# A change to a kernel

A Trainium2 kernel in raw Bass. Each change is traced through the code before it is run; then its result is given, and at the end why.

## The inputs

From the reference program:

~~~python
kernel_name = 'mk_perceiver_d2_seqx_r8_9b854c'
~~~

The reference program's inputs, by name, type and shape:

~~~text
x: float32 [128, 32, 128]
ctx_1024: float32 [128, 257, 128]
mask_1x1xSxS2_fk0: float32 [1, 1, 32, 257]
mask_BxS2_bk0: bool [128, 257]
L0_attn_w_qkv: float32 [128, 3072]
L0_attn_w_out: float32 [1024, 128]
L0_attn_b_out: float32 [128]
L0_ffn_ln1_weight: float32 [128]
L0_ffn_ln1_bias: float32 [128]
L0_ffn_ln2_weight: float32 [128]
L0_ffn_ln2_bias: float32 [128]
L0_ffn_qkv_weight: float32 [192, 128]
L0_ffn_proj_weight: float32 [128, 128]
L0_ffn_router_weight: float32 [128, 8]
L0_ffn_moe_w1: float32 [8, 128, 256]
L0_ffn_moe_w2: float32 [8, 256, 128]
L1_xattn_Wq: float32 [128, 128]
L1_xattn_Wk: float32 [128, 128]
L1_xattn_Wv: float32 [128, 128]
L1_xattn_Wo: float32 [128, 128]
L1_attn_norm_w: float32 [128]
L1_attn_Wq: float32 [128, 1024]
L1_attn_Wkv: float32 [128, 1024]
L1_attn_Wout: float32 [512, 128]
L1_attn_q_gamma: float32 [16, 64]
L1_attn_k_gamma: float32 [8, 64]
L1_ffn_w1s: float32 [128, 512]
L1_ffn_w2s: float32 [128, 512]
L1_ffn_w3s: float32 [512, 128]
L1_ffn_W1: float32 [8, 128, 512]
L1_ffn_W2: float32 [8, 128, 512]
L1_ffn_W3: float32 [8, 512, 128]
L1_ffn_Wg: float32 [128, 8]
~~~

## The kernel

This version passes the check below. Parts that the changes do not touch are left out, as marked.

~~~python
from contextlib import ExitStack
import numpy as np
import concourse.bass as bass
from concourse import mybir
ALU = mybir.AluOpType
ACT = mybir.ActivationFunctionType
F32 = mybir.dt.float32
U8 = mybir.dt.uint8
U32 = mybir.dt.uint32
AX = mybir.AxisListType.X
P = 128
B, S, D = 128, 32, 128
NT = B * S // P
# ... lines 14 to 19 left out
ST = NT + 8
# ... lines 21 to 23 left out
def steps(eng, n, body, ways=2):
    assert (n - 4) % ways == 0
    for t in range(3):
        body(t, t % ways, t == 0, False)
    with eng.Fori(0, (n - 4) // ways) as i:
        for w in range(ways):
            body(ways * i + 3 + w, (3 + w) % ways, False, False)
    body(n - 1, (n - 1) % ways, False, True)
# ... lines 32 to 35 left out
def wait_apart(eng, sem, value):
    wait(eng, sem, value)
    if not isinstance(value, int):
        eng.wait_ge(sem, 1)
def ts(t, w):
    return bass.ds(t * w, w)
# ... lines 42 to 58 left out
def residual_tile(dve, k, t, add, chain, done, late=1):
# ... lines 60 to 94 left out
def stage_ctx_glu(nc, k, x, ident, ctxN, ctx_last, ahead):
    NC, LAST = 2, J - 1
    JF = NC * P
    with ExitStack() as ctx:
        def sb(name, shape, dt=F32):
            return ctx.enter_context(nc.sbuf_tensor("glu_" + name, shape, dt))
        sems, scope = [], ExitStack()
        def sem(name):
            sems.append(scope.enter_context(nc.semaphore("glu_" + name)))
            return sems[-1]
        WAYS = 4
# ... lines 106 to 115 left out
        FIRST = WAYS
        GROUPS = ((0, FIRST), (4, 12), (12, 22), (22, 32))
        dve_waited, pool_waited = sem("dve_waited"), sem("pool_waited")
# ... lines 119 to 128 left out
        turned = sem("x_transposed")
# ... lines 130 to 143 left out
        def _(sp):
            clear_stale(sp, k)
            def load(t, slot):
                sp.dma_start(cN[slot][:, :, :], ctxN[t]).then_inc(landed[slot], 16)
# ... lines 148 to 150 left out
            def load_x(g):
                lo, hi = GROUPS[g]
# ... lines 153 to 183 left out
            def transpose(t, slot):
                pe.wait_ge(normed, t + 1)
                wait(pe, xt_ready, t)
                pe.transpose(pX[:, 0:P], xn[slot % 2][:, :], k.ident[:, :]).then_inc(turned, 1)
# ... lines 188 to 219 left out
            def body(t, slot):
                nxt, second = after(t, slot, 1), after(t, slot, 2)
                if isinstance(t, int) and t == 0:
                    pe.wait_ge(ident_landed, 16)
                    pe.wait_ge(lasts_landed, 16)
                    pe.transpose(pG[:, 0:P], lN[:, :], k.ident[:, :]).then_inc(lasts_turned, 1)
                    for b in range(BT):
                        ctx_transpose(t, slot, b)
                    transpose(t, slot)
                    transpose(*nxt)
                    h(t, slot)
                if nxt:
                    for b in range(BT):
                        ctx_transpose(*nxt, b)
                if not (isinstance(t, int) and t == 0):
                    y(t - 1, (slot - 1) % WAYS)
                g_transpose(t, slot)
                if nxt:
                    h(*nxt)
                if second:
                    transpose(*second)
# ... lines 241 to 260 left out
            def body(t, slot):
                nxt, second = after(t, slot, 1), after(t, slot, 2)
                if isinstance(t, int) and t == 0:
                    act.wait_ge(lasts_turned, 1)
                    act.activation(lT[:, :], pG[:, 0:P], ACT.Copy).then_inc(lasts_copied, 1)
                    ctx_copy(t, slot, 0)
                    ctx_copy(t, slot, 2)
                    copy(t, slot)
                    copy(*nxt)
                    gelu(t, slot)
                if nxt:
                    ctx_copy(*nxt, 0)
                    ctx_copy(*nxt, 2)
                g_copy(t, slot)
                if nxt:
                    gelu(*nxt)
                if second:
                    copy(*second)
# ... lines 279 to 358 left out
            def body(t, slot):
                nxt, fourth = after(t, slot, 1), after(t, slot, FIRST)
                if isinstance(t, int) and t == 0:
                    for n in range(FIRST):
                        deviation(n, n)
                    pool.wait_ge(lasts_copied, 1)
                    put_last(t, slot)
                if nxt:
                    put_last(*nxt)
                if fourth:
                    deviation(*fourth)
# ... lines 370 to 374 left out
def stage_linear_attention(nc, k, w, wo, bo, ahead):
    H, DH = 16, 64
    HALF = 8
    W = HALF * DH
    NC = W // P
    SCALE = DH ** -0.5
    with ExitStack() as ctx:
        def sb(name, shape, dt=F32):
            return ctx.enter_context(nc.sbuf_tensor("lin_" + name, shape, dt))
        sems, scope = [], ExitStack()
        def sem(name):
            sems.append(scope.enter_context(nc.semaphore("lin_" + name)))
            return sems[-1]
# ... lines 388 to 411 left out
        turned = sem("x_transposed")
# ... lines 413 to 420 left out
        x_kept, pool_waited = sem("x_kept"), sem("pool_waited")
# ... lines 422 to 438 left out
        def _(pe):
# ... lines 440 to 454 left out
            def wv_transpose():
                for c in range(2 * NC):
                    pe.transpose(pZ[c // NC][:, c % NC * P:(c % NC + 1) * P],
                                 w[:, 2, c // NC, c % NC * P:(c % NC + 1) * P], k.ident[:, :]).then_inc(wv_turned, 1)
# ... lines 459 to 472 left out
            def a(t, h):
# ... lines 474 to 478 left out
                pe.sem_inc(pe_waited, 1)
# ... lines 480 to 488 left out
            def z(t, slot, h):
# ... lines 490 to 493 left out
                pe.sem_inc(pe_waited, 1)
# ... lines 495 to 508 left out
            def body(t, slot, first, last):
# ... lines 510 to 512 left out
                for h in range(2):
                    before = (t, 0) if h else (t - 1, 1)
# ... lines 515 to 544 left out
        def _(act):
            def x_copy(t, slot):
                act.wait_ge(turned, t + 1)
# ... lines 548 to 572 left out
            def body(t, slot, first, last):
                if first:
                    x_copy(t, slot)
                for h in range(2):
                    u = unit(t, h)
                    before = (t, 0) if h else (t - 1, 1)
# ... lines 579 to 600 left out
        def _(pool):
# ... lines 602 to 605 left out
            def body(t, slot, first, last):
                pool.wait_ge(normed, t + 1)
                pool.tensor_tensor(k.X[:, t, :], k.X[:, t, :], bo[:, :], ALU.add).then_inc(biased, 1)
                wait(pool, z_made, 2 * (t - 1))
                pool.sem_inc(pool_waited, 1)
                pool.tensor_copy(xk[slot][:, :], xn[slot][:, :]).then_inc(x_kept, 1)
                for h in range(2):
                    u = unit(t, h)
                    if h or not first:
                        k_norm(u - 1, 1 - h)
                    pool.wait_ge(qrec, u + 1)
                    wait(pool, qt_made, u - 1)
                    pool.tensor_tensor(qn[h][:, :, :], qs[h][:, :, :], spread(rq[h][:, :], DH),
                                       ALU.mult).then_inc(qnorm, 1)
                if last:
                    k_norm(unit(t, 1), 1)
            steps(pool, NT, body)
        @block.vector
        def _(dve):
            def norm(t, slot):
                wait(dve, turned, t - 1)
# ... lines 627 to 640 left out
            def body(t, slot, first, last):
# ... lines 642 to 674 left out
                if last:
                    k_sum(unit(t, 1), 1)
                    k_recip(unit(t, 1), 1)
                    aggregate(dve, k, added, 2 * NT - 4, 0, NT - 2)
# ... lines 679 to 685 stand in the diff
    CLAMP = 50.0
    SCALE = DH ** -0.5
    V1 = DH + 1
    with ExitStack() as ctx:
        def sb(name, shape, dt=F32):
            return ctx.enter_context(nc.sbuf_tensor("gqa_" + name, shape, dt))
        sems, scope = [], ExitStack()
        def sem(name):
            sems.append(scope.enter_context(nc.semaphore("gqa_" + name)))
            return sems[-1]
# ... lines 696 to 712 left out
        on = [sb(f"o_head{i}", [P, 2, 4, DH]) for i in range(2)]
# ... lines 714 to 722 left out
        normed, turned, xt_ready = sem("x_normed"), sem("x_transposed"), sem("xT_copied")
# ... lines 724 to 727 left out
        s_made, tanhed, exped, masked = sem("scores_made"), sem("tanh_done"), sem("exp_done"), sem("p_masked")
        pv_made, recip, onorm, osum = sem("pv_made"), sem("recip_done"), sem("o_normed"), sem("o_summed")
# ... lines 730 to 737 stand in the diff
            return (t - (n - h + 1) // 2, (h - n) % 2)
        def v_slot(t, h, slot, n):
            return 2 * ((slot + (n - h + 1) // 2) % 2) + (h - n) % 2
# ... lines 741 to 752 stand in the diff
            def x_transpose(t, slot):
                pe.wait_ge(normed, t + 1)
                pe.transpose(pKV[1][:, 0:P], xn[slot][:, :], k.ident[:, :]).then_inc(turned, 1)
            def q(t, slot, h):
# ... lines 757 to 763 left out
                pe.matmul(pQ[h][:, :], xT[slot][:, :], w_q[:, h, :], start=True, stop=True).then_inc(q_made, 1)
            def kv(t, slot, h, last):
                if h and not last:
                    pe.wait_ge(xt_ready, t + 2)
                pe.matmul(pKV[h][:, :], xT[slot][:, :], w_kv[:, h, :], start=True, stop=True).then_inc(kv_made, 1)
# ... lines 769 to 779 left out
            def scores(t, h):
# ... lines 781 to 784 left out
                pe.sem_inc(pe_waited, 1)
# ... lines 786 to 793 left out
            def pv(t, h, vs, tanhs):
# ... lines 795 to 797 left out
                for part in (1, 0):
                    if part == 0:
                        pe.wait_ge(tanhed, tanhs)
                    pe.sem_inc(pe_waited, 1)
# ... lines 802 to 856 left out
        def _(act):
            def x_copy(t, slot):
                act.wait_ge(turned, t + 1)
                wait(act, kv_made, 2 * (t - 2) + 2)
                act.activation(xT[slot][:, :], pKV[1][:, 0:P], ACT.Copy, scale=nw[:, 0:1]).then_inc(xt_ready, 1)
# ... lines 862 to 911 left out
        def _(pool):
# ... lines 913 to 920 left out
            def p_mask(t, h):
                u = unit(t, h)
                pool.wait_ge(exped, u + 1)
                wait(pool, pv_made, u - 1)
                pool.tensor_tensor(pm[h][:, :, :], ex[h][:, :, :], mask[:, :].unsqueeze(1).broadcast_to([P, H, S]),
# ... lines 926 to 932 stand in the diff
                    pool.wait_ge(const_set, 5)
                for h in range(2):
                    u = unit(t, h)
                    if not first and not (h == 0 and isinstance(t, int) and t < 2):
                        o_sum(*((t - 1, 1 - slot, 0) if h else (t - 2, slot, 1)))
                    pool.wait_ge(smin, u + 1)
                    wait(pool, scaled, 2 * u - 2)
                    pool.tensor_tensor(rn[h][:, :], sm[h][:, :], half_neg[:, :], ALU.pow).then_inc(rnorm, 1)
                    if h or not first:
                        p_mask(*ago(t, h, 1))
                if last:
                    o_sum(t - 1, 1 - slot, 1)
                    p_mask(t, 1)
                    o_sum(t, slot, 0)
                    o_sum(t, slot, 1)
            steps(pool, NT, body)
        @block.vector
        def _(dve):
            def norm(t, slot):
                wait(dve, turned, t - 1)
# ... lines 953 to 971 left out
            def o_norm(t, h):
# ... lines 973 to 977 left out
                dve.tensor_tensor(on[h][:, :, :, :], out_both[:, :, :, 0:DH],
                                  rs[h][:, :, :].unsqueeze(3).broadcast_to([P, 2, 4, DH]), ALU.mult).then_inc(onorm, 1)
# ... lines 980 to 1025 left out
def stage_norm_transpose(nc, k, name, src, rows, wb=None, wr=None, hidden=False):
    with ExitStack() as ctx:
        def sb(nm, shape, dt=F32):
            return ctx.enter_context(nc.sbuf_tensor(f"{name}_{nm}", shape, dt))
        def sem(nm):
            return k.semaphore(f"{name}_{nm}")
        pT, pL = k.bank[0:3], k.bank[3]
        normed, turned, copied = sem("normed"), sem("transposed"), sem("copied")
        rstd = k.MS if hidden else k.RSTD
# ... lines 1035 to 1037 left out
        def _(pe):
            def logits(t):
                pe.wait_ge(copied, t + 1)
                pe.matmul(pL[:, 8 * t:8 * t + 8], k.LT[:, t, :], wr[:, :], start=True, stop=True).then_inc(l_made, 1)
# ... lines 1042 to 1048 stand in the diff
                logits(NT - 2)
                logits(NT - 1)
        @block.scalar
        def _(act):
            for t in range(NT):
                act.wait_ge(turned, t + 1)
                if wb is not None:
                    act.activation(k.LT[:, t, :], pT[t % 3][:, 0:P], ACT.Identity, bias=wb[:, 1:2],
                                   scale=wb[:, 0:1]).then_inc(copied, 1)
                else:
                    act.activation(k.LT[:, t, :], pT[t % 3][:, 0:P], ACT.Copy).then_inc(copied, 1)
# ... lines 1060 to 1066 stand in the diff
                dve.tensor_copy(k.LG[:, :, :], pL[:, 0:8 * NT].rearrange("p (t e) -> p t e", e=8)).then_inc(l_copied, 1)
def stage_batch_attention(nc, k, w_q, w_k, w_v, hdiag, cadd):
    G, QH, HD = 4, 4, 8
# ... lines 1070 to 1072 left out
    with ExitStack() as ctx:
        def sb(name, shape, dt=F32):
            return ctx.enter_context(nc.sbuf_tensor("bat_" + name, shape, dt))
        sems, scope = [], ExitStack()
        def sem(name):
            sems.append(scope.enter_context(nc.semaphore("bat_" + name)))
            return sems[-1]
# ... lines 1080 to 1089 left out
        pS, pT, pO, pF = k.bank[0:4], k.bank[4:6], k.bank[6], k.bank[7]
# ... lines 1091 to 1107 left out
        def _(pe):
# ... lines 1109 to 1128 left out
            def pv(s, slot):
# ... lines 1130 to 1132 left out
                for out, of in ((OC, lambda g, at: va[slot][:, g, at]), (RC, lambda g, at: ones[:, at])):
                    for i in range(QH):
                        at = slice(AT0 - HD * i, AT0 - HD * i + W)
# ... lines 1136 to 1162 left out
        def _(act):
# ... lines 1164 to 1176 left out
            def t_copy(s, slot, g):
                act.wait_ge(t_made, G * s + g + 1)
                wait(act, pv_made, s - 1)
                act.activation(pt[slot][g][:, :], pT[g % 2][:, :], ACT.Copy).then_inc(t_copied, 1)
            def keep_row(t):
                act.activation(k.HID[:, t, :], k.X[:, t, :], ACT.Identity, bias=k.SHIFT[:, ts(t, 1)],
                               scale=k.RSTD[:, ts(t, 1)]).then_inc(kept, 1)
# ... lines 1184 to 1221 left out
            def body(s, slot, first, last):
                if first:
                    stage(s, slot)
                    for i in range(2):
                        pool.memset(va[i][:, :, :], 0.0).then_inc(ones_set, 1)
                    pool.memset(ones[:, :], 0.0).then_inc(ones_set, 1)
                    pool.wait_ge(ones_set, 3)
                    pool.memset(ones[:, AT0:AT0 + HD], 1.0).then_inc(ones_set, 1)
                    pool.tensor_scalar(hscaled[:, :], hdiag[:, :], SCALE, 0.0, ALU.mult, ALU.add).then_inc(scaled, 1)
                    pool.wait_ge(scaled, 1)
                    spread_k(s, slot)
                if not last:
                    stage(s + 1, 1 - slot)
                shift(s, 0)
                shift(s, 1)
                if not last:
                    spread_k(s + 1, 1 - slot)
                shift(s, 2)
                shift(s, 3)
            steps(pool, S, body)
        @block.vector
        def _(dve):
            def largest(s, g):
# ... lines 1245 to 1247 left out
                dve.sem_inc(dve_waited, 1)
# ... lines 1249 to 1256 left out
            def body(s, slot, first, last):
                for g in range(G):
                    largest(s, g)
                if not first:
                    o_norm(s - 1, 1 - slot)
                if last:
                    o_norm(s, slot)
            steps(dve, S, body)
def stage_projection(nc, k, w, wb, wr):
    W = 4
    NG = NT // W
    with ExitStack() as ctx:
        def sb(name, shape, dt=F32):
            return ctx.enter_context(nc.sbuf_tensor("prj_" + name, shape, dt))
        def sem(name):
            return k.semaphore("prj_" + name)
        xr = [sb(f"rows{i}", [P, W, D]) for i in range(2)]
        pY, pT, pL = k.bank[0:4], k.bank[4:6], k.bank[6]
        made, hid_added, stats, aggregated, rooted, rstd_ready = (sem(n) for n in (
            "made", "hidden_added", "stats", "aggregated", "rooted", "rstd_ready"))
        normed, turned, copied, l_made, l_copied, summed = (sem(n) for n in (
# ... lines 1278 to 1284 left out
        def _(pe):
# ... lines 1286 to 1290 left out
            def turn(g):
# ... lines 1292 to 1295 left out
                m.then_inc(turned, 1)
# ... lines 1297 to 1311 left out
        def _(act):
            def root(g):
                act.wait_ge(aggregated, W * g + W)
                act.activation(k.SD[:, span(g)], k.MV[:, span(g), 1], ACT.Sqrt, bias=k.eps[:, 0:1]).then_inc(rooted, 1)
            def copy(g):
                act.wait_ge(turned, g + 1)
# ... lines 1318 to 1325 left out
        def _(dve):
            def add(g):
# ... lines 1328 to 1333 left out
                for t in tiles(g):
                    dve.wait_ge(stats, t + 1)
                    dve.bn_aggr(k.MV[:, t, :], k.BNS[:, t, :]).then_inc(aggregated, 1)
            def norm(g):
# ... lines 1338 to 1340 left out
                wait(dve, turned, g - 1)
# ... lines 1342 to 1352 left out
        def _(pool):
            for g in range(NG):
                pool.wait_ge(hid_added, g + 1)
                pool.tensor_tensor(k.X[:, span(g), :], k.X[:, span(g), :], k.HID[:, span(g), :], ALU.add)\
                    .then_inc(summed, 1)
# ... lines 1358 to 1362 left out
def stage_experts_two(nc, k, low, down, w1, w2):
    E, F = 8, 256
    CAP = -(-(B * S * 2 * 5) // (E * 4))
    NF = F // P
    TB = 4
    NB = NT // TB
    with ExitStack() as ctx:
        def sb(name, shape, dt=F32):
            return ctx.enter_context(nc.sbuf_tensor("moe_" + name, shape, dt))
        sems, scope = [], ExitStack()
        def sem(name):
            sems.append(scope.enter_context(nc.semaphore("moe_" + name)))
            return sems[-1]
# ... lines 1376 to 1381 left out
        WAYS = 4
# ... lines 1383 to 1401 left out
        def _(pe):
# ... lines 1403 to 1407 left out
            def h(b, e):
                n = E * b + e
                wait(pe, gelued, NF * (n - 1))
# ... lines 1411 to 1413 left out
            def y(n, e):
                pe.wait_ge(gelued, NF * n + NF)
# ... lines 1416 to 1423 left out
            def body(b, first, last):
                for e in range(E):
                    h(b, e)
                    if e or not first:
                        y(E * b + e - 1, (e - 1) % E)
                    if first and e == 2:
                        ranks()
                if last:
                    y(E * b + E - 1, E - 1)
            blocks(pe, body)
        @block.scalar
        def _(act):
            def body(b, first, last):
                for e in range(E):
                    n = E * b + e
                    wait(act, y_made, n - 1)
                    for c in range(NF):
                        act.wait_ge(h_made, NF * n + c + 1)
                        act.activation(ge[e % 2][:, c, :], pH[e % 2][c][:, :], ACT.Gelu_apprx_tanh)\
                            .then_inc(gelued, 1)
# ... lines 1444 to 1447 left out
        def _(dve):
# ... lines 1449 to 1486 left out
            def body(b, first, last):
                if last:
                    aggregate(dve, k, stats, TB * b, 0, TB * b)
                for e in range(E):
                    n = E * b + e
                    dve.wait_ge(y_made, n + 1)
                    for i in range(TB):
                        t = b * TB + i
                        if e:
                            dve.wait_ge(added, TB * n - TB + i + 1)
                        dve.scalar_tensor_tensor(out=k.X[:, t, :], in0=pY[e % WAYS][:, i * D:(i + 1) * D],
                                                 scalar=k.COMB[:, t, e:e + 1], in1=k.X[:, t, :],
                                                 op0=ALU.mult, op1=ALU.add).then_inc(added, 1)
                wait_apart(dve, added, TB * (E * b + E))
                for i in range(TB):
                    dve.bn_stats(k.BNS[:, b * TB + i, :], k.X[:, b * TB + i, :]).then_inc(stats, 1)
# ... lines 1503 to 1514 stand in the diff
        def sb(name, shape, dt=F32):
            return ctx.enter_context(nc.sbuf_tensor(name, shape, dt))
        sems, scope = [], ExitStack()
        def sem(name):
            sems.append(scope.enter_context(nc.semaphore("last_" + name)))
            return sems[-1]
# ... lines 1521 to 1524 left out
        need, full = sb("top_tokens_of", [P, E]), sb("top_tiles_compared", [P, E, NT])
        ends = [sb(f"top_ends{i}", [P, E]) for i in range(2)]
# ... lines 1527 to 1533 stand in the diff
        we = [sb(f"slt_w{i}", [P, 2, F]) for i in range(2)]
        yo = [sb(f"slt_y{i}", [P, D]) for i in range(2)]
        pA, pB, pSY, pT = k.bank[0:2], k.bank[2:4], k.bank[4:6], k.bank[4:6]
        pR, pC, pY = k.bank[6], k.bank[7], k.bank[6:8]
        chain, ones_set, sel_ready, ranked, slots_known = (sem(n) for n in (
            "chain", "ones_set", "selected_ready", "ranks_made", "slots_known"))
# ... lines 1540 to 1546 stand in the diff
            "x_transposed", "xT_copied", "weights_picked", "h_made", "tile_gelu_done", "tile_gated", "y_made", "y_copied"))
        ctx.callback(leave_stale, k, sems, scope)
        block = ctx.enter_context(nc.Block())
        @block.sync
        def _(sp):
            def load(t, slot):
                sp.dma_start(xr[slot][:, :], rows[ts(t, P), :]).then_inc(landed[slot], 16)
            clear_stale(sp, k)
# ... lines 1555 to 1564 stand in the diff
                sp.dma_start(rows_of[:, lo:hi, :], k.X[:, lo:hi, :]).then_inc(kept, 16)
            sp.wait_ge(kept, 16 * len(GROUPS))
# ... lines 1567 to 1587 stand in the diff
                n = b * NF + c
                x = k.LT[:, ts(b, TB), :]
# ... lines 1590 to 1592 left out
            def shared_y(b, c):
                pe.wait_ge(gated, b * NF + c + 1)
                if c == 0:
                    wait(pe, added, TB * (b - 1))
                for i in range(TB):
                    m = pe.matmul(pSY[b % 2][:, i * D:(i + 1) * D], sg[c % 2][:, i * P:(i + 1) * P], v3[:, c, :],
                                  start=(c == 0 and i == 0), stop=(c == NF - 1 and i == TB - 1),
                                  skip_group_check=True)
                m.then_inc(sy_made, 1)
            def ranks():
                pe.wait_ge(ones_set, 1)
                pe.wait_ge(sel_ready, 1)
                pe.matmul(pR[:, 0:NT * E], low[:, :], sel[:, :, :], start=True, stop=True)
                pe.matmul(pC[:, 0:NT * E], ones[:, :], sel[:, :, :], start=True, stop=True).then_inc(ranked, 1)
            def transpose(t, slot):
# ... lines 1608 to 1614 stand in the diff
                wait(pe, t_gated, t - 1)
                for half, bank in enumerate((pA, pB)):
                    for c in range(NF):
# ... lines 1618 to 1620 left out
            def y(t, slot):
                e = pe.value_load(k.TE[0:1, ts(t, 1)], min_val=0, max_val=E - 1)
                pe.wait_ge(t_gated, t + 1)
                wait(pe, y_copied, t - 1)
                for c in range(NF):
# ... lines 1626 to 1628 left out
            def body(t, slot, first, last):
                if first:
                    transpose(t, slot)
                if not last:
                    transpose(t + 1, (slot + 1) % WAYS)
                h(t, slot)
                if not first:
                    y(t - 1, (slot - 1) % WAYS)
                if last:
                    y(t, slot)
# ... lines 1639 to 1660 left out
        def _(act):
# ... lines 1662 to 1665 left out
            def x_copy(t, slot):
                act.wait_ge(turned, t + 1)
                wait(act, h_made, 2 * (t - 1))
                act.activation(xT[slot % 2][:, :], pT[slot % 2][:, 0:P], ACT.Copy).then_inc(xt_ready, 1)
            def y_copy(t, slot):
                act.wait_ge(y_made, t + 1)
                half = t // 2 if isinstance(t, int) else (t - slot % 2) // 2
                wait(act, stored[slot % 2], 16 * half)
                act.activation(yo[slot % 2][:, :], pY[slot % 2][:, 0:D], ACT.Copy).then_inc(y_copied, 1)
            def body(t, slot, first, last):
                if first:
                    x_copy(t, slot)
                if not last:
                    x_copy(t + 1, (slot + 1) % WAYS)
                act.wait_ge(h_made, 2 * t + 1)
                wait(act, t_gated, t - 1)
                act.activation(ta[slot % 2][:, :], pA[slot % 2][:, :], ACT.Gelu).then_inc(t_gelued, 1)
                if not first:
                    y_copy(t - 1, (slot - 1) % WAYS)
                if last:
                    y_copy(t, slot)
# ... lines 1687 to 1692 left out
        def _(dve):
# ... lines 1694 to 1698 left out
            def gate(b, c):
                n = b * NF + c
# ... lines 1701 to 1704 left out
            def add(b):
                dve.wait_ge(sy_made, NF * b + NF)
# ... lines 1707 to 1715 stand in the diff
                dve.tensor_copy(we[slot % 2][:, :, :], w12[:, ts(e, 2), :]).then_inc(picked, 1)
            def body(t, slot, first, last):
                if first:
                    dve.wait_ge(slots_known, 1)
                    pick(t, slot)
                if not last:
                    pick(t + 1, (slot + 1) % WAYS)
                dve.wait_ge(t_gelued, t + 1)
                dve.wait_ge(h_made, 2 * t + 2)
                wait(dve, y_made, t - 1)
                dve.tensor_tensor(tg[slot % 2][:, :], ta[slot % 2][:, :], pB[slot % 2][:, :],
                                  ALU.mult).then_inc(t_gated, 1)
            link(dve.tensor_reduce(top[:, :], k.LG[:, :, :], AX, ALU.max))
            first_of(dve, link, tmp[:, :, :], sel[:, :, :], k.LG[:, :, :], top[:, :], down[:, :])
            dve.sem_inc(sel_ready, 1)
# ... lines 1731 to 1733 left out
            ahead = pR[:, 0:NT * E].rearrange("p (t e) -> p t e", e=E)
# ... lines 1735 to 1764 left out
            dve.tensor_copy(k.SLOT[:, :], top[:, :]).then_inc(slots_known, 1)
            gate(0, 3)
            for b in range(1, FIRST):
                for c in range(NF):
# ... lines 1769 to 1772 left out
            steps(dve, ST, body, WAYS)
            for b in range(FIRST, NB):
                for c in range(NF):
# ... lines 1776 to 1784 stand in the diff
    PADDED = 1e9
    with ExitStack() as ctx:
        def sb(name, shape, dt=F32):
            return ctx.enter_context(nc.sbuf_tensor("xat_" + name, shape, dt))
        sems, scope = [], ExitStack()
        def sem(name):
            sems.append(scope.enter_context(nc.semaphore("xat_" + name)))
            return sems[-1]
        wq, wqr, wk, wv, wo, qtab, cosk, sink, hdiag, mask, hrow = preloaded
# ... lines 1794 to 1818 left out
        pS, pK, ring = k.bank[0:4], k.bank[4], k.bank[5:8]
# ... lines 1820 to 1824 left out
        normed, turned, xt_ready = sem("x_normed"), sem("x_transposed"), sem("xT_copied")
# ... lines 1826 to 1835 left out
        dve_waited, pool_waited = sem("dve_waited"), sem("pool_waited")
# ... lines 1837 to 1846 left out
        def _(sp):
            def load(t, slot, first, last):
                wait(sp, kept, t - 1)
                wait(sp, padded, t - 1)
                sp.dma_start(pad[slot][:, :, :], d["xat_pad"][t].partition_broadcast(P)).then_inc(pad_landed[slot], 16)
                wait(sp, v_made, BT * (t - 1))
                wait(sp, ck_ready, t - 1)
                sp.dma_start(cT[slot][:, :, :], d["ctxT"][t]).then_inc(landed[slot], 16)
            steps(sp, NT, load)
            clear_stale(sp, k)
            for dst, src in ahead:
                sp.dma_start(dst, src).then_inc(next_loaded, 16)
            sp.wait_ge(next_loaded, 16 * len(ahead))
        @block.tensor
        def _(pe):
# ... lines 1862 to 1892 left out
            def v(t, slot, j, at):
# ... lines 1894 to 1900 left out
                pe.transpose(dst[:, PC], pl[j % 2][:, :, :], k.ident[:, :]).then_inc(v_made, 1)
            def x_transpose(t, slot, at):
                pe.wait_ge(normed, t + 1)
                pe.transpose(unit_bank(*at)[:, 0:P], xn[slot][:, :], k.ident[:, :]).then_inc(turned, 1)
# ... lines 1905 to 1909 left out
            def y(t, slot, at):
                pe.wait_ge(o_kept, BT * t + BT)
                dst = unit_bank(*at)
                pe.matmul(dst[:, 0:P], os_[slot][:, :, :], wo[:, :], start=True, stop=True).then_inc(y_made, 1)
# ... lines 1914 to 1993 left out
        def _(act):
            def x_copy(t, slot, at):
                act.wait_ge(turned, t + 1)
                wait(act, q_made, t - 1)
                act.activation(xT[slot][:, :], unit_bank(*at)[:, 0:P], ACT.Copy).then_inc(xt_ready, 1)
# ... lines 1999 to 2113 left out
        def _(dve):
            def norm(t, slot):
                wait(dve, turned, t - 1)
# ... lines 2117 to 2129 left out
            def least(t, slot, j, g):
# ... lines 2131 to 2137 left out
                dve.sem_inc(dve_waited, 1)
                dve.tensor_tensor_reduce(sx[j % 2][:, g, :], pS[g][:, 0:J], mb[slot][:, j, :], 1.0, BIG,
                                         ALU.add, ALU.min, mn[j % 2][g][:, 0:1]).then_inc(s_masked, 1)
            def t_copy(t, slot, j, g, at):
# ... lines 2142 to 2144 left out
                dve.tensor_copy(pt[j % 2][g][:, :], unit_bank(*at)[:, 0:NC * P]).then_inc(pd_copied, 1)
# ... lines 2146 to 2159 left out
            def o_scale(t, slot, j, at):
                u = BT * t + j
                dve.wait_ge(o_mixed, u + 1)
                dve.tensor_tensor(om[j % 2][:, :, :], om[j % 2][:, :, :],
                                  unit_bank(*at)[:, RC].rearrange("p (h q) -> p h q", q=S), ALU.mult).then_inc(o_scaled, 1)
# ... lines 2165 to 2173 left out
            def body(t, slot, first, last):
                if first:
                    norm(t, slot)
                    dve.tensor_scalar(nmask[:, :], mask[:, :], -1.0, 0.0, ALU.mult, ALU.add).then_inc(negated, 1)
# ... lines 2178 to 2234 left out
def build(nc, a, out):
    with ExitStack() as ctx:
        k = Core(nc, ctx)
        def sb(name, shape, dt=F32):
            return ctx.enter_context(nc.sbuf_tensor(name, shape, dt))
        k.psum = ctx.enter_context(nc.psum_tensor("bank", [P, 8, 512], F32))
        k.bank = [k.psum[:, i, :] for i in range(8)]
        k.X = sb("X", [P, NT, D])
        k.MV = sb("mean_var", [P, NT, 2])
        k.RSTD = sb("rstd", [P, NT])
# ... lines 2245 to 2249 left out
        k.ident = sb("ident", [P, P])
        k.LG = sb("logits", [P, NT, 8])
        k.COMB = sb("expert_shares", [P, NT, 8])
        gqa = [sb("gqa_w_q", [P, 2, 512]), sb("gqa_w_kv", [P, 2, 512]), sb("gqa_w_out", [P, 4, D]),
               sb("gqa_gamma", [P, 2, 6]), sb("gqa_norm_w", [P, 1]), sb("gqa_causal", [P, S])]
        low, down = sb("earlier_rows", [P, P]), sb("countdown", [P, 8])
        with ExitStack() as early:
            def eb(name, shape):
                return early.enter_context(nc.sbuf_tensor(name, shape, F32))
# ... lines 2259 to 2262 left out
            ln_b, ln_d, router = eb("ln3b_weight_bias", [P, 2]), eb("ln3d_weight_bias", [P, 2]), eb("moe_router", [P, 8])
# ... lines 2264 to 2282 left out
            with ExitStack() as moe:
                k.HID = moe.enter_context(nc.sbuf_tensor("hidden", [P, NT, D], F32))
                k.LT = moe.enter_context(nc.sbuf_tensor("ln_T", [P, NT, P], F32))
                k.AT = moe.enter_context(nc.sbuf_tensor("attn_T", [P, NT, P], F32))
                deviation_phase(nc, k, "ln3", twice=True)
                stage_norm_transpose(nc, k, "ln3b", k.X, k.AT, ln_b, hidden=True)
                stage_batch_attention(nc, k, *bat)
                stage_projection(nc, k, wproj, ln_d, router)
                stage_experts_two(nc, k, low, down, *moe_w)
            deviation_phase(nc, k, "ln4")
            stage_cross_attention(nc, k, a, xat, for_clamped)
# ... lines 2294 to 2311 stand in the diff
                clear_stale(sp, k)
        k.stale_scope.close()
def layouts(i):
    g = {n: np.ascontiguousarray(v) for n, v in i.items()}
    o = {"x": g["x"]}
    o["ident"] = np.eye(P, dtype=np.float32)
    ctx = np.zeros((B, JP, D), np.float32)
# ... lines 2319 to 2324 left out
    row = np.arange(P)
# ... lines 2326 to 2329 left out
    order = [half * 8 + 2 * (2 * (c // 2) + r) + c % 2 for half in range(2) for c in range(4) for r in range(2)]
# ... lines 2331 to 2339 left out
    o["bat_wk"] = np.tile(qkv[:, 32:40], (1, 4, 1)).reshape(P, D).T
    o["bat_wv"] = qkv[:, 40:48].reshape(32, D).T
    o["bat_wproj"] = g["L0_ffn_proj_weight"].T
    o["bat_head_diag"] = ((row[:, None] % 32) // 8 == np.arange(4)[None]).astype(np.float32)
    o["bat_causal"] = np.where(row[:, None] >= row[None], 0.0, -1e30).astype(np.float32)
    o["moe_ln1"] = np.stack([g["L0_ffn_ln1_weight"], g["L0_ffn_ln1_bias"]], 1)
    o["moe_ln2"] = np.stack([g["L0_ffn_ln2_weight"], g["L0_ffn_ln2_bias"]], 1)
    o["moe_router"] = g["L0_ffn_router_weight"]
    o["earlier"] = (row[:, None] < row[None]).astype(np.float32)
    o["countdown"] = np.tile(np.arange(8, 0, -1, dtype=np.float32), (P, 1))
# ... lines 2350 to 2355 stand in the diff
    o["glx_shared1"], o["glx_shared2"] = g["L1_ffn_w1s"][None], g["L1_ffn_w2s"][None]
    o["glx_shared3"] = g["L1_ffn_w3s"].reshape(1, 4, P, D).transpose(0, 2, 1, 3)
    swap = np.arange(P) ^ 1
# ... lines 2359 to 2361 left out
    inv = (1.0 / 10000.0 ** (np.arange(0, 8, 2, dtype=np.float32) / 8)).astype(np.float32)
    angle = np.arange(J, dtype=np.float32)[:, None] * np.concatenate([inv, inv])[None]
    sign = np.where(np.arange(8) % 2, 1.0, -1.0)
    cos, sin = np.tile(np.cos(angle).T, (16, 1)), np.tile((np.sin(angle) * sign).T, (16, 1))
# ... lines 2366 to 2371 left out
    o["xat_mask"] = np.tile(g["mask_1x1xSxS2_fk0"].reshape(S, J), (4, 1))
    o["xat_pad"] = g["mask_BxS2_bk0"].reshape(NT, BT * J)
    return {n: np.ascontiguousarray(v) for n, v in o.items()}
def kernel(**inputs):
# ... lines 2376 to 2379 left out
    arrays, a = {}, {}
    for name, v in layouts(inputs).items():
# ... lines 2382 to 2389 stand in the diff
~~~

## The check

Each version is built for the chip and then run in the instruction-level simulator with its race detector on. The run must end, and the outputs must be finite and agree with the reference within bounds. A version can fail by a data race, a semaphore race, a deadlock, NaN or inf, wrong values, a read of memory that it has not written, or a refusal by the build. The simulator fills memory that was never written with NaN and refuses most reads of bytes that still belong to an earlier tile. The race detector takes semaphore waits and drains, with what follows from them, as order. Queue order serves between TensorE's matmuls and transposes, except in the row-tile case below; on another engine it does not order a compute instruction's write after an earlier compute instruction's read, whatever the distance. It also counts as data races, when nothing orders them, two engines on one PSUM bank and 32-partition quadrant, reads included; two matmuls from different row tiles of one tiling mode into one bank and quadrant; and two Pool instructions in which different Q7 cores both read or both write the same 16 partitions, the cores being counted from each operand's start partition. A wait on an engine's compute instruction covers its earlier compute instructions. Most reads of SBUF or PSUM bytes last written under another tensor's name are refused, padding included.

## Change 1, to the kernel above

~~~diff
--- before.py
+++ after.py
@@ -679,7 +679,7 @@
                     add(t - 1)
                     add(t)
             steps(dve, NT, body)
-def stage_clamped_attention(nc, k, w_q, w_kv, wo, gam, nw, mask, slots, ahead):
+def stage_clamped_attention(nc, k, w_q, w_kv, wo, gam, nw, mask, empty, slots, ahead):
     H, DH = 8, 64
     KH = 4
     NQ, NK = H * DH // P, KH * DH // P
@@ -730,8 +730,8 @@
         ot_made, ot_copied, y_made = sem("o_transposed"), sem("oT_copied"), sem("y_made")
         added = sem("residual_chain")
         pe_waited = sem("pe_waited")
-        zero = sb("zero_rows", [P, D])
-        zero_set, cleared = sem("zero_set"), sem("slots_cleared")
+        zero = sb("empty_rows", [P, D + 1])
+        empty_landed, cleared = sem("empty_rows_landed"), sem("slots_cleared")
         ctx.callback(leave_stale, k, sems, scope)
         block = ctx.enter_context(nc.Block())
         def ago(t, h, n):
@@ -741,12 +741,13 @@
         @block.sync
         def _(sp):
             clear_stale(sp, k)
+            sp.dma_start(zero[:, :], empty).then_inc(empty_landed, 16)
             for dst, src in ahead:
                 sp.dma_start(dst, src).then_inc(next_loaded, 16)
             sp.wait_ge(next_loaded, 16 * len(ahead))
-            sp.wait_ge(zero_set, 1)
+            sp.wait_ge(empty_landed, 16)
             sp.dma_start(slots.rearrange("(m p) d -> p m d", p=P),
-                         zero[:, :].unsqueeze(1).broadcast_to([P, ST, D])).then_inc(cleared, 16)
+                         zero[:, :].unsqueeze(1).broadcast_to([P, ST, D + 1])).then_inc(cleared, 16)
             sp.wait_ge(cleared, 16)
         @block.tensor
         def _(pe):
@@ -926,7 +927,6 @@
                                    ALU.mult).then_inc(masked, 1)
             def body(t, slot, first, last):
                 if first:
-                    pool.memset(zero[:, :], 0.0).then_inc(zero_set, 1)
                     for i in range(4):
                         pool.memset(va[i][:, :, DH:V1], 1.0).then_inc(const_set, 1)
                     pool.memset(half_neg[:, :], -0.5).then_inc(const_set, 1)
@@ -1042,7 +1042,7 @@
             for t in range(NT):
                 pe.wait_ge(normed, t + 1)
                 wait(pe, copied, t - 2)
-                pe.transpose(pT[t % 3][:, 0:P], rows[:, t, :], k.ident[:, :]).then_inc(turned, 1)
+                pe.transpose(pT[t % 3][:, 0:P], rows[:, t, 0:D], k.ident[:, :]).then_inc(turned, 1)
                 if wr is not None and t >= 2:
                     logits(t - 2)
             if wr is not None:
@@ -1060,7 +1060,7 @@
         @block.vector
         def _(dve):
             for t in range(NT):
-                dve.tensor_scalar(rows[:, t, :], src[:, t, :], k.MV[:, t, 0:1], rstd[:, t:t + 1],
+                dve.tensor_scalar(rows[:, t, 0:D], src[:, t, :], k.MV[:, t, 0:1], rstd[:, t:t + 1],
                                   ALU.subtract, ALU.mult).then_inc(normed, 1)
             if wr is not None:
                 dve.wait_ge(l_made, NT)
@@ -1503,12 +1503,12 @@
                 if last:
                     aggregate(dve, k, stats, NT, TB * b, NT)
             blocks(dve, body)
-def stage_routed_experts(nc, k, low, down, at, shared, w12, w3, rows, results, out):
+def stage_routed_experts(nc, k, low, down, at, shared, w12, w3, tokens, rows, results, out):
     E, F = 8, 512
     NF = F // P
     TB = 4
     NB, FIRST = NT // TB, 6
-    WAYS = 4
+    WAYS = 6
     GROUPS = ((0, 8), (8, 16), (16, 24), (24, 28), (28, 32))
     v1, v2, v3 = shared
     with ExitStack() as ctx:
@@ -1527,7 +1527,8 @@
         past, te = sb("top_tiles_past", [P, ST, E]), sb("top_tile_expert", [P, ST])
         sa = [sb(f"glx_gelu{i}", [P, TB * P]) for i in range(2)]
         sg = [sb(f"glx_gh{i}", [P, TB * P]) for i in range(2)]
-        xr = [sb(f"slt_rows{i}", [P, D]) for i in range(WAYS)]
+        xr = [sb(f"slt_rows{i}", [P, D + 1]) for i in range(WAYS)]
+        res = sb("results_by_token", [P, NT, D])
         xT = [sb(f"slt_xT{i}", [P, P]) for i in range(2)]
         ta = [sb(f"slt_gelu{i}", [P, F]) for i in range(2)]
         tg = [sb(f"slt_gh_T{i}", [P, F]) for i in range(2)]
@@ -1540,7 +1541,8 @@
         a_made, b_made, gelued, gated, sy_made, added = (sem(n) for n in (
             "a_made", "b_made", "gelu_done", "gated", "shared_y_made", "shared_added"))
         scattered, summed, kept = sem("rows_scattered"), sem("results_added"), sem("out_stored")
-        gathered = [sem(f"gathered{g}") for g in range(len(GROUPS))]
+        numbered = sem("rows_numbered")
+        gathered = [sem(f"results_landed{g}") for g in range(len(GROUPS))]
         landed = [sem(f"rows_landed{i}") for i in range(WAYS)]
         stored = [sem(f"y_stored{i}") for i in range(2)]
         turned, xt_ready, picked, h_made, t_gelued, t_gated, y_made, y_copied = (sem(n) for n in (
@@ -1555,10 +1557,21 @@
             sp.wait_ge(scattered, 16 * NT)
             for t in range(WAYS):
                 load(t, t)
-            with sp.Fori(0, ST // WAYS - 1) as i:
+            def again(before, t, w, stores):
+                sp.wait_ge(turned, before + 1)
+                sp.wait_ge(stored[w % 2], stores)
+                load(t, w)
+            TURNS = ST // WAYS - 1
+            with sp.Fori(0, TURNS) as i:
                 for w in range(WAYS):
-                    sp.wait_ge(turned, WAYS * i + w + 1)
-                    load(WAYS * i + w + WAYS, w)
+                    again(WAYS * i + w, WAYS * i + w + WAYS, w, 16 * (WAYS // 2 * i + w // 2 + 1))
+            for t in range(WAYS * (TURNS + 1), ST):
+                again(t - WAYS, t, t % WAYS, 16 * ((t - WAYS) // 2 + 1))
+            for w in range(2):
+                sp.wait_ge(stored[w], 8 * ST)
+            of_tokens = results[0:NT * P, :].rearrange("(p t) d -> p t d", t=NT)
+            for g, (lo, hi) in enumerate(GROUPS):
+                sp.dma_start(res[:, lo:hi, :], of_tokens[:, lo:hi, :]).then_inc(gathered[g], 16)
             rows_of = out.rearrange("(t b) s h -> (b s) t h", b=BT)
             for g, (lo, hi) in enumerate(GROUPS):
                 sp.wait_ge(summed, g + 1)
@@ -1567,21 +1580,17 @@
         @block.gpsimd
         def _(pool):
             pool.memset(ones[:, :], 1.0).then_inc(ones_set, 1)
+            pool.tensor_copy(k.XN[:, :, D:D + 1].bitcast(U32), tokens[:, :].unsqueeze(2)).then_inc(numbered, 1)
+            pool.wait_ge(numbered, 1)
             pool.wait_ge(slots_known, 1)
             for t in range(NT):
                 pool.indirect_dma_start(rows, bass.IndirectOffsetOnAxis(k.SLOT[:, t:t + 1], 0), k.XN[:, t, :],
                                         None).then_inc(scattered, 16)
-            pool.wait_ge(scattered, 16 * NT)
-            with pool.Fori(0, ST // 2) as i:
-                for w in range(2):
-                    wait_apart(pool, y_copied, 2 * i + w + 1)
-                    pool.dma_start(results[ts(2 * i + w, P), :], yo[w][:, :]).then_inc(stored[w], 16)
-            pool.wait_ge(stored[0], 8 * ST)
-            pool.wait_ge(stored[1], 8 * ST)
-            for g, (lo, hi) in enumerate(GROUPS):
-                for t in range(lo, hi):
-                    pool.indirect_dma_start(k.XN[:, t, :], None, results,
-                                            bass.IndirectOffsetOnAxis(k.SLOT[:, t:t + 1], 0)).then_inc(gathered[g], 16)
+            def body(t, slot, first, last):
+                wait_apart(pool, y_copied, t + 1)
+                pool.indirect_dma_start(results, bass.IndirectOffsetOnAxis(xr[slot][:, D:D + 1].bitcast(U32), 0),
+                                        yo[slot % 2][:, :], None).then_inc(stored[slot % 2], 16)
+            steps(pool, ST, body, WAYS)
         @block.tensor
         def _(pe):
             def ab(b, c):
@@ -1608,7 +1617,7 @@
                 pe.wait_ge(landed[slot], 16 * (t // WAYS + 1) if isinstance(t, int) else
                            16 * ((t - slot) // WAYS + 1))
                 wait(pe, xt_ready, t - 1)
-                pe.transpose(pT[slot % 2][:, 0:P], xr[slot][:, :], k.ident[:, :]).then_inc(turned, 1)
+                pe.transpose(pT[slot % 2][:, 0:P], xr[slot][:, 0:D], k.ident[:, :]).then_inc(turned, 1)
             def h(t, slot):
                 pe.wait_ge(xt_ready, t + 1)
                 pe.wait_ge(picked, t + 1)
@@ -1707,9 +1716,9 @@
                 dve.tensor_tensor(k.X[:, ts(b, TB), :], k.X[:, ts(b, TB), :],
                                   pSY[b % 2][:, :].rearrange("p (i d) -> p i d", d=D), ALU.add).then_inc(added, TB)
             def sum_results(g, lo, hi):
-                dve.wait_ge(gathered[g], 16 * (hi - lo))
+                dve.wait_ge(gathered[g], 16)
                 dve.wait_ge(added, hi)
-                dve.tensor_tensor(k.X[:, lo:hi, :], k.X[:, lo:hi, :], k.XN[:, lo:hi, :], ALU.add).then_inc(summed, 1)
+                dve.tensor_tensor(k.X[:, lo:hi, :], k.X[:, lo:hi, :], res[:, lo:hi, :], ALU.add).then_inc(summed, 1)
             def pick(t, slot):
                 e = dve.value_load(k.TE[0:1, ts(t, 1)], min_val=0, max_val=E - 1)
                 wait(dve, h_made, 2 * (t - 1))
@@ -1776,9 +1785,10 @@
                     gate(b, c)
                     if c == 1 and b > FIRST:
                         add(b - 1)
+                    if b == NB - 1:
+                        sum_results(c, *GROUPS[c])
             add(NB - 1)
-            for g, (lo, hi) in enumerate(GROUPS):
-                sum_results(g, lo, hi)
+            sum_results(NF, *GROUPS[NF])
 def stage_cross_attention(nc, k, d, preloaded, ahead):
     G, QH, HD = 4, 4, 8
     NC, LAST = 2, J - 1
@@ -2294,18 +2304,19 @@
         k.SLOT = sb("slot_of_token", [P, NT], U32)
         k.TE = sb("expert_of_tile", [P, ST], U32)
         counts, router = sb("counts", [P, ST]), sb("glx_router", [P, 8])
+        tokens = sb("token_numbers", [P, NT], U32)
         w12, w3 = sb("expert_w12", [P, 16, 512]), sb("expert_w3", [P, 8 * 512])
         shared = [sb("shared_w1", [P, 512]), sb("shared_w2", [P, 512]), sb("shared_w3", [P, 4, D])]
-        for_last = [(counts[:, :], a["counts"]), (router[:, :], a["glx_router"]),
+        for_last = [(counts[:, :], a["counts"]), (tokens[:, :], a["token_numbers"]), (router[:, :], a["glx_router"]),
                     (shared[0][:, :], a["glx_shared1"][0]), (shared[1][:, :], a["glx_shared2"][0]),
                     (shared[2][:, :, :], a["glx_shared3"][0]),
                     (w12[:, :, :], a["glx_w12"]), (w3[:, :], a["glx_w3"])]
         deviation_phase(nc, k, "ln5", rms=True)
-        stage_clamped_attention(nc, k, *gqa, a["slot_rows"], for_last)
-        k.LT, k.XN = sb("ln6_T", [P, NT, P]), sb("rows_normed", [P, NT, D])
+        stage_clamped_attention(nc, k, *gqa, a["empty_rows"], a["slot_rows"], for_last)
+        k.LT, k.XN = sb("ln6_T", [P, NT, P]), sb("rows_normed", [P, NT, D + 1])
         deviation_phase(nc, k, "ln6")
         stage_norm_transpose(nc, k, "ln6a", k.X, k.XN, wr=router)
-        stage_routed_experts(nc, k, low, down, counts, shared, w12, w3, a["slot_rows"], a["slot_results"], out)
+        stage_routed_experts(nc, k, low, down, counts, shared, w12, w3, tokens, a["slot_rows"], a["token_results"], out)
         with nc.Block() as block:
             @block.sync
             def _(sp):
@@ -2350,6 +2361,10 @@
     o["moe_w1"] = g["L0_ffn_moe_w1"].transpose(1, 0, 2)
     o["moe_w2"] = g["L0_ffn_moe_w2"].reshape(8, 2, P, D).transpose(2, 0, 1, 3)
     o["counts"] = np.tile(np.arange(ST, dtype=np.float32), (P, 1))
+    o["token_numbers"] = (row[:, None] * NT + np.arange(NT)[None]).astype(np.uint32)
+    empty = np.zeros((P, D + 1), np.float32)
+    empty.view(np.uint32)[:, D] = NT * P + row
+    o["empty_rows"] = empty
     o["glx_router"] = g["L1_ffn_Wg"]
     o["glx_w12"] = np.stack([g["L1_ffn_W1"], g["L1_ffn_W2"]], 1).transpose(2, 0, 1, 3).reshape(P, 16, 512)
     o["glx_w3"] = g["L1_ffn_W3"].reshape(8, 4, P, D).transpose(2, 0, 1, 3).reshape(P, -1)
@@ -2382,8 +2397,8 @@
         arrays[f"in_{name}"] = v
         a[name] = nc.dram_tensor(f"in_{name}", v.shape, _mybir.dt.from_np(v.dtype), kind="ExternalInput").ap()
     out = nc.dram_tensor("out_0", (B, S, D), F32, kind="ExternalOutput").ap()
-    for name in ("slot_rows", "slot_results"):
-        a[name] = nc.dram_tensor(name, (ST * P, D), F32, kind="Internal").ap()
+    for name, shape in (("slot_rows", (ST * P, D + 1)), ("token_results", (NT * P + P, D))):
+        a[name] = nc.dram_tensor(name, shape, F32, kind="Internal").ap()
     build(nc, a, out)
     r = _run(nc, [arrays], core_ids=[0])
     return r.results[0]["out_0"]
~~~

### Trace

1. Hunks in order.
- `stage_clamped_attention`: new argument `empty`; `zero` becomes `empty_rows` [128,129]; `zero_set` becomes `empty_landed`; SP loads `zero`, waits, broadcasts it over `slots` at width 129; Pool's memset of `zero` goes.
- `stage_norm_transpose`: transpose and `tensor_scalar` use `rows[:, t, 0:D]`.
- `stage_routed_experts`: `WAYS` 4 to 6; `xr` [128,129]; new `res` [128,32,128]; new semaphore `numbered`; `gathered` renamed.
- SP: `again` waits on `turned` and `stored`; tail loop; five DMAs from `results` into `res` on `gathered[g]`.
- Pool: copy of `tokens` into column 128 of `k.XN`; the wait on `scattered` goes; stores become indirect scatters indexed by `xr[slot][:, 128]`; gathers go.
- PE: transpose reads `xr[slot][:, 0:D]`.
- DVE: `sum_results` waits for 16 and reads `res`; groups 0 to 3 move into the last block.
- `build`, `layouts`, `kernel`: `tokens`, `k.XN` [128,32,129], `token_numbers`, `empty_rows`, `slot_rows` (5120,129), `token_results` (4224,128).

2. `steps` with ST = 40, ways = 6. (40 − 4) % 6 = 0, so the assert holds. Tiles 0 to 2 are peeled; six trips give t = 6i+3+w with slot (3+w) % 6 = t % 6; tile 39 has slot 3. Six is even, so `slot % 2` = t % 2 for `xT`, `yo`, `pT`, `pY`, `we`. The PE and ACT calls of `steps` are left out; their bodies use `WAYS`.

3. `landed` waits in the loop: `16 * ((t - slot) // WAYS + 1)`. Trip 0, w=2 looks ahead to t+1 = 6, slot 0: 32, the second load of slot 0. Tile 39: (39−3)//6+1 = 7, so 112; slot 3 is loaded with tiles 3, 9, …, 39, seven loads. In `y_copy`, `(t - slot % 2) // 2` for tile 7 gives 3, the three earlier odd stores. The division by 6 of a loop expression is new: t − slot is 6i plus a multiple of 6, so the value is exact. How the builder lowers it is not printed.

4. SP loads. TURNS = 40//6 − 1 = 5; trips load tiles 6 to 35, the tail 36 to 39. Is `xr[w]` overwritten while the scatter still reads its index column? Trip 0, w=0: before=0, `stored[0]` ≥ 16, the scatter of tile 0. Trip 0, w=3: `stored[1]` ≥ 32, tiles 1 and 3. Trip 4, w=5: before=29, 16·(12+2+1) = 240, fifteen odd tiles up to 29. Tail t=36: before=30, 16·16 on `stored[0]`; t=39: before=33, 16·17 on `stored[1]`. Each value is 16·(before//2+1). The `turned` wait covers PE's read.

5. Can different increments meet these `stored` waits? The Trainium skill, "DMA: Bandwidth & Descriptors", warns that two DMAs in flight on one semaphore can fill each other's count. Scatter t+2 needs `y_copied` ≥ t+3, and ACT's `y_copy(t+2)` first waits `stored[t%2]` ≥ 16·((t+2)//2), the full count of scatter t. One DMA per semaphore is in flight at a time. SP's new wait for that same value follows the same chain: the next increment is issued only after ACT has seen the value reached.

6. Cycle check. Load t needs scatter t−6, which needs `y_copy(t-6)` in ACT body t−5, which first runs `x_copy(t-4)` and so needs transposes up to t−4 only. `y(t-6)` runs in PE body t−5, after transpose(t−4). Those need loads up to t−4, issued earlier. PE first waits on load t in body t−1. No cycle forms.

7. Removed wait `pool.wait_ge(scattered, 16 * NT)`. Does the scatter read `xr[slot]` before it lands? Chain: `landed` → PE transpose → `turned` → `xt_ready` → `h_made` → `t_gated` → `y_made` → `y_copied` → Pool's wait. SP's loads still follow `scattered` ≥ 512. The index read is ordered after the load by that chain.

8. Column 128 of `k.XN`. Pool's copy has U32 on both sides, both in SBUF, both from partition 0; values reach 4095. `tokens` lands under `next_loaded`, whose wait is `16 * len(ahead)` and grows with the list. The write is followed by `pool.wait_ge(numbered, 1)` before the scatters read all 129 columns. Columns 0:128 come from the earlier `ln6a` block. The neighbour memset writes `ones`, a different tensor, and reads nothing; each core writes its own 16 partitions in both. Does the earlier content of those bytes matter? The copy writes them under the name `rows_normed` before any read. For `ln3b`, `k.AT[:, t, 0:D]` is the whole row.

9. Index bits seen as float32. Numbers up to 4223 are subnormals, finite, and only DMAs carry them; source and destination dtype agree, so no cast occurs. PE reads columns 0:128 only.

10. Empty slots. Row m·128+p of `slot_rows` gets index 4096+p, at most 4223, inside 4224 rows. Within one scatter, partition p holds either a token below 4096 or 4096+p, so indices are unique, as the same skill page requires. Across scatters: row 4096+p is written by every tile whose partition p is empty. 4096 tokens fill 5120 slots, so 1024 empty slots share 128 rows, on average eight writers each. Same-parity scatters are ordered by step 5. Are scatter t (`stored[0]`) and scatter t+1 (`stored[1]`) ordered? Scatter t+1 waits for `y_copied` ≥ t+2; `y_copy(t+1)` waits only for scatter t−1. Its `y_made` chain goes through load t+1, which waits for scatter t−5. Nothing waits for scatter t. The skill page states that two DMAs from one queue are not ordered.

11. Do adjacent tiles share an empty partition? Each expert takes ceil(n/128) tiles; the sum is at most 39 with eight experts unless exact multiples reduce it further, so at least tile 39 holds no token if experts are packed from tile 0. Tile 38 is then wholly empty or the partly filled last tile of an expert. Either way scatters 38 and 39 both write some row 4096+p. The slot computation is left out; by counting alone, 1024 empty slots over 40 tiles make such a pair very likely. Beyond the dummy rows, both scatters name all of `results` as destination with data-dependent rows. This is an unordered write-after-write in DRAM. The removed stores wrote disjoint `results[ts(2*i+w, P), :]`, so the overlap is new. The rows are never read: `of_tokens` covers 0:4096.

12. Read-back. SP waits `stored[w]` ≥ 320, twenty scatters each. Row p·32+t maps to `res[p, t]`, matching `token_numbers`. Each token has one slot, so all 4096 rows are written. One DMA per `gathered[g]`, wait 16.

13. Moved `sum_results`. With b=7: c=0 waits `added` ≥ 8, c=1 ≥ 16, c=2 ≥ 24, c=3 ≥ 28. `add(5)` precedes b=6's end (FIRST=6, lines left out), and `add(6)` at b=7, c=1 gives 28. All waits are met by earlier DVE instructions. `gathered` depends on the tile loop, which DVE finished in `steps`; whether ACT's and PE's tile loops precede blocks 6 and 7 is in lines left out. `add(7)` writes tiles 28:32, disjoint from groups 0 to 3.

14. Space. `res` adds 16 KiB, `xr` about 1 KiB. Visible live tensors: `w12` 32, `w3` 16, shared 6, X, LT, XN, `res` 64, gqa 10, stage buffers about 27 KiB, roughly 155 of about 208 KiB.

15. Weighing. Counts, indices, space and cycles close. The one open fault is steps 10 and 11: consecutive scatters on different semaphores write the same dummy rows of `token_results` with no wait between them. Outputs are unaffected, so a pass depends on the detector not recording these indirect writes. The forecast is a data race in DRAM.

Verdict before the run: it fails with a data race (chance of passing: 30 in 100).

### Result

The version failed with a data race.

~~~text
RaceCondition: Single-core race (core 0)
WRITE(token_results) without proper synchronization with prior op WRITE(token_results) that updates last_y_stored1 to 288, but this WRITE only waited on last_y_stored1 >= 272 since its last clear or decrement (32 increments before that are not counted). Both are SDMA packets (numbered per (queue, engine) ring, over the whole run, in the order their producers registered them): prior is packet #67 on SWDGE queue 0 (qPoolDynamic) engine 8; current is packet #68 on SWDGE queue 0 (qPoolDynamic) engine 8: same ring (engine 8), but no packet from #67 up to (not including) #68 carries DMB or WB, and a [cut]
Prior Instruction I-13045 :  PL DMACopy out=[dt.float32@token_results_set:[[128, 4224], [1, 128]]] in=[dt.float32@slt_y1_set:[[128, 128], [1, 128]], dt.uint32@slt_rows5_set+128:[[129, 128], [1, 1]], R[Pool_last_index_13043]] queue=qPoolDynamic mode=Copy oob_is_err=True cce_op=AluOpType.bypass single_packet=False ant_dge_precooked=False  update:S[last_y_stored1]+=16
Current Instruction I-13052 :  PL DMACopy out=[dt.float32@token_results_set:[[128, 4224], [1, 128]]] in=[dt.float32@slt_y0_set:[[128, 128], [1, 128]], dt.uint32@slt_rows0_set+128:[[129, 128], [1, 1]], R[Pool_last_index_13050]] queue=qPoolDynamic mode=Copy oob_is_err=True cce_op=AluOpType.bypass single_packet=False ant_dge_precooked=False  update:S[last_y_stored0]+=16
~~~

## Trying a fix

Steps 10 and 11 found this fault. `last_y_stored1` reaching 288 is the prior scatter, tile 35 (18 odd stores); the current one, `slt_rows0`, is tile 36 and inherits only 272, tile 33. Each scatter needs its predecessor's full count, which one Pool wait supplies.

~~~diff
--- before.py
+++ after.py
@@ -1588,4 +1588,5 @@
                                         None).then_inc(scattered, 16)
             def body(t, slot, first, last):
+                wait(pool, stored[(slot + 1) % 2], 16 * ((t + slot % 2) // 2))
                 wait_apart(pool, y_copied, t + 1)
                 pool.indirect_dma_start(results, bass.IndirectOffsetOnAxis(xr[slot][:, D:D + 1].bitcast(U32), 0),
~~~

Tile 36 now waits for 288 on `stored[1]`, and tile 35 for 288 on `stored[0]`, the eighteenth even store, so all scatters run one after another. The next increment of the awaited semaphore is issued later by Pool itself, and no cycle arises because scatter t−1 needs nothing from scatter t. Tile 0 asks for 0. Remaining risks are the lowering of the halved loop expression and a fault in the moved `sum_results` or the read-back. Chance of passing: 83 in 100.

The patched version passed the check.

The run confirms that the added wait closes the reported race and that the halved loop expression lowers; the patched version was not run on a chip. The fault is cured with more order than needed: scatters of opposite parity no longer overlap, even where their rows are disjoint. "Each scatter needs its predecessor's full count" holds only where rows are shared. The two parities could instead be given different dummy rows; `empty` alone cannot do that, since one `[P, D + 1]` block is broadcast to all `ST` tiles, so the broadcast into `slots` and the 128 spare rows of `token_results` would have to change with it.

## Why change 1 failed

The deciding rule is in the message, and the Trainium skill, "DMA: Bandwidth & Descriptors", agrees: sharing a ring does not order two DMA writes; waiting for the first one's full completion count before the second is issued does. The earlier kernel also left opposite-parity stores unordered, but they went to disjoint rows, `results[ts(2 * i + w, P), :]`.

On a chip the failing version's writes would also be unordered, but `of_tokens` reads only rows 0:4096, so by the code the output is unharmed (not run).

The trace in hindsight. The forecast of a data race was right, and step 10 decided it. Step 11 argued for a pair at tiles 38 and 39, assuming the left-out slot packing; the run met tiles 35 and 36 first. Step 14 is low: "stage buffers about 27 KiB"; the printed `sa`, `sg`, `ta`, `tg`, `we`, `xT`, `yo`, `xr` alone make 29. The result settles step 15's doubt: indirect writes are recorded. Step 11's remark that both scatters name all of `results` is no second fault: the 32 scatters into `rows` share one destination with no wait between them and were not reported, so rows appear to count by index. Steps 2, 3 and 13 rested partly on left-out lines; the patched version passed with those parts unchanged.

To carry over. When fixed-slice stores become indirect scatters, list the destination index of every padding entry. A dummy row shared between DMAs needs a completion wait between them, or each DMA that can be in flight at the same time needs a row of its own, even if the row is never read.
